# A change to a kernel

A Trainium2 kernel in raw Bass. Each change is traced through the code before it is run; then its result is given, and at the end why.

## The inputs

From the reference program:

~~~python
kernel_name = 'mk_xattn_ffn_d1_seqx_r2_1de055'
~~~

The reference program's inputs, by name, type and shape:

~~~text
x: float32 [2, 1024, 2048]
pos_BxS: int32 [2, 1024]
ctx_1024: float32 [2, 2048, 512]
L0_xattn_attn_read_w: float32 [512, 3, 4]
L0_xattn_attn_read_g: float32 [1536]
L0_xattn_attn_read_b: float32 [1536]
L0_xattn_qkv_w: float32 [3, 512, 512]
L0_xattn_attn_wod_w: float32 [520, 512]
L0_xattn_attn_wab_w: float32 [112, 512]
L0_xattn_attn_wab_b: float32 [112]
L0_xattn_attn_du_w: float32 [512, 8]
L0_xattn_attn_du_b: float32 [512]
L0_xattn_mlp_read_w: float32 [512, 2, 4]
L0_xattn_mlp_read_g: float32 [1024]
L0_xattn_mlp_read_b: float32 [1024]
L0_xattn_mlp_wod_w: float32 [520, 2048]
L0_xattn_mlp_wab_w: float32 [112, 2048]
L0_xattn_mlp_wab_b: float32 [112]
L0_xattn_mlp_du_w: float32 [512, 8]
L0_xattn_mlp_du_b: float32 [512]
L0_ffn_weight_q: int32 [2048, 2048]
L0_ffn_scale: float32 [2048, 32]
L0_ffn_zp: float32 [2048, 32]
L0_ffn_bias: float32 [2048]
~~~

## The kernel

This version passes the check below. Parts that the changes do not touch are left out, as marked.

~~~python
import math
from contextlib import ExitStack
import numpy as np
import concourse.bass as bass
from concourse import mybir
F32 = mybir.dt.float32
F32R = mybir.dt.float32r
I32 = mybir.dt.int32
BF16 = mybir.dt.bfloat16
ALU = mybir.AluOpType
ACT = mybir.ActivationFunctionType
AX = mybir.AxisListType.X
ds = bass.ds
P = 128
# ... lines 15 to 27 left out
TILES = T // P
# ... lines 29 to 82 left out
    def sb(name, shape, dt=F32):
        return ctx.enter_context(nc.sbuf_tensor(tag + name, shape, dt))
# ... lines 85 to 94 left out
    sb, ps, sem = allocators(nc, ctx, "c_")
# ... lines 96 to 126 left out
    sb, _, _ = allocators(nc, ctx, "v_")
# ... lines 128 to 132 left out
        sb, ps, sem = allocators(nc, ctx, "s1_")
# ... lines 134 to 270 left out
        sb, ps, sem = allocators(nc, ctx, "s1_")
# ... lines 272 to 559 left out
        sb, ps, sem = allocators(nc, ctx, "s2_")
# ... lines 561 to 807 left out
        sb, ps, sem = allocators(nc, ctx, "s3_")
# ... lines 809 to 890 left out
        sb, _, sem = allocators(nc, ctx, "s3_")
# ... lines 892 to 1324 left out
        sb, ps, sem = allocators(nc, ctx, "s5_")
# ... lines 1326 to 1374 left out
        sb, _, sem = allocators(nc, ctx, "s5_")
# ... lines 1376 to 1611 left out
                    outs = pa[:, p, O0:B0].rearrange("p (s r) -> p s r", r=RH)
                    pool.wait_ge(gate_ok, count(s - 2, 1, 1))
                    if (s - 3).exists():
                        pool.wait_ge(sub_ok, count(s - 3, 2, 1))
                    pool.tensor_tensor(slots(g[:]), spread(outs.unsqueeze(1), P, C - 1, HS, RH),
                                       rows16(gate[:, 3], C - 1), ALU.mult).then_inc(g_ok, 1)
                    if (s - 3).exists():
                        pool.wait_ge(prod_ok, count(s - 3, 1, 1))
                    pool.tensor_tensor(t[:, C - 1].rearrange("p (s r) -> p s r", r=RH), outs,
                                       spread(pa[:, p, K0:].unsqueeze(1), P, HS, RH), ALU.mult).then_inc(g_ok, 1)
                    pool.wait_ge(g_ok, count(s - 2, 2, 2))
                    pool.wait_ge(h_in[p], dma_count(s - 2, 2, 1))
                    pool.tensor_tensor(cells(t[:, 0:C - 1]), planes(hin[:, p], blocks=True)[:, 0:C - 1], cells(g[:]),
                                       ALU.subtract).then_inc(t_ok, 1)
                def body(s, p, live):
                    if live(0):
                        lo_y(s, p, 0)
                        lo_y(s, p, 1)
                    if live(2):
                        gates(s, p)
                        gains(s, p)
                steps(pool, TILES, LAST, 2, body, LAST + 1)
            @block.vector
            def _(dve):
                def update(s, q):
                    dve.wait_ge(bar_ok, count(s - 3, 1, 1))
                    dve.wait_ge(t_ok, count(s - 3, 1, 1))
                    dve.tensor_tensor(flat(psAB[:]), flat(psAB[:]), flat(t[:]), ALU.mult).then_inc(prod_ok, 1)
                    dve.wait_ge(prod_ok, count(s - 3, 1, 1))
                    dve.tensor_tensor(flat(psAB[:, 0:C - 1]), flat(psAB[:, 0:C - 1]), flat(g[:]), ALU.add)\
                       .then_inc(sub_ok, 1)
                    dve.wait_ge(h_in[q], dma_count(s - 3, 2, 1))
                    dve.tensor_tensor(psAB[:, C - 1].rearrange("p (t j) -> p t j", j=HD),
                                      psAB[:, C - 1].rearrange("p (t j) -> p t j", j=HD),
                                      planes(hin[:, q], blocks=True)[:, C - 1], ALU.add).then_inc(sub_ok, 1)
                    dve.wait_ge(sub_ok, count(s - 3, 2, 2))
                    dve.wait_ge(xin_in, dma_count(s - 3, 1, 1))
                    if (s - 5).exists():
                        dve.wait_ge(xn_ok, count(s - 5, 1, 1))
                        dve.wait_ge(st_out[q], dma_count(s - 5, 2, 1))
                    dve.tensor_tensor(res[:, q], flat(psAB[:]), xin[:], ALU.add).then_inc(res_ok, 1)
                def statistics(s, q):
                    dve.wait_ge(res_ok, count(s - 3, 1, 1))
                    for j in range(4):
                        dve.bn_stats(nst[:, j], res[:, q, j * 512:(j + 1) * 512]).then_inc(st_e, 1)
                    dve.wait_ge(st_e, count(s - 3, 5, 4))
                    if (s - 4).exists():
                        dve.wait_ge(ln_e, count(s - 4, 4, 4))
                    dve.sem_inc(k["settled"], 1)
                    dve.bn_aggr(st[:, 0:2], nst[:]).then_inc(st_e, 1)
                def gates(s, p):
                    if (s - 3).exists():
                        dve.wait_ge(res_ok, count(s - 3, 1, 1))
                    dve.wait_ge(sp_e, count(s - 2, 4, 4))
                    dve.scalar_tensor_tensor(psAB[:, C - 1], psT[1][:], 0.0, sp_[:, 0:H], ALU.max, ALU.add)\
                       .then_inc(delta_ok, 1)
                    dve.wait_ge(den_ok, count(s - 2, 1, 1))
                    dve.reciprocal(gate[:, 2], gate[:, 1]).then_inc(inv_ok, 1)
                    dve.wait_ge(delta_ok, count(s - 2, 1, 1))
                    delta = psAB[:, C - 1].rearrange("p (s r) -> p s r", r=RH)
                    dve.tensor_tensor(slots(psAB[:, 0:C - 1]), spread(delta.unsqueeze(1), P, C - 1, HS, RH),
                                      rows16(gate[:, 0], C - 1), ALU.mult).then_inc(ab_ok, 1)
                def body(s, p, live):
                    if live(3):
                        update(s, 1 - p)
                    if live(2):
                        gates(s, p)
                    if live(3):
                        statistics(s, 1 - p)
                steps(dve, TILES, LAST, 2, body, LAST + 1)
def build_mlp(nc, io, k):
    CH = 4
    NC_ = TILES // CH
    with ExitStack() as ctx:
        sb, ps, sem = allocators(nc, ctx, "s4_")
        RR = 4
        xh = sb("m_xh", [P, TILES, 2 * KH, P], F32R)
        xl = sb("m_xl", [P, TILES, 2 * KH, P], F32R)
        raw = sb("m_raw", [P, RR, 2 * KH, P])
        wraw = sb("m_wraw", [P, 2, 2 * KH, P])
# ... lines 1692 to 1698 stand in the diff
        x_hi, x_lo = sem("x_hi"), sem("x_lo")
        w_in = [sem(f"w_in{p}") for p in range(2)]
        w_hi, w_lo = sem("w_hi"), sem("w_lo")
        mm_g, mm_u = sem("mm_g"), sem("mm_u")
        sil_ok, mo_ok = sem("sil_ok"), sem("mo_ok")
        mo_out = [sem(f"mo_out{p}") for p in range(2)]
        with nc.Block() as block:
            @block.sync
            def _(sp):
                def load_weights(s, p):
                    if (s - 2).exists():
                        sp.wait_ge(w_lo, count(s - 2, 1, 1))
                    sp.sem_inc(k["settled"], 1)
                    sp.dma_start(wraw[:, p].rearrange("p t j -> p (t j)"),
                                 io["wmlp"][ds(s.at(), 1)].rearrange("o p f -> (o p) f")).then_inc(w_in[p], 16)
                def load_reads(s, p, live):
                    if not live(0):
                        return
                    if (s - RR).exists():
                        sp.wait_ge(x_lo, count(s - RR, 1, 1))
                    sp.sem_inc(k["settled"], 1)
                    sp.dma_start(raw[:, p].rearrange("p t j -> p (t j)"),
                                 io["giT"][ds(s.at(), 1)].rearrange("o p f -> (o p) f")).then_inc(r_in[p], 16)
                def body(s, p, live):
                    if live(0) and not (s.reg is None and s.off < 2):
                        load_weights(s, p)
                    if live(2):
                        sp.wait_ge(mo_ok, count(s - 2, NC_, NC_))
                        sp.sem_inc(k["settled"], 1)
                        dst = io["mlpT"].rearrange("t p (m j) -> p t m j", j=P)[:, :, ds((s - 2).at(), 1), :]
                        dst = dst.rearrange("p t o j -> p t (o j)")
                        sp.dma_start(dst, mo[:, p].rearrange("p c (t j) -> p (c t) j", j=P)).then_inc(mo_out[p], 16)
                for i in range(2):
                    load_weights(Step(None, i, KM), i)
                steps(sp, TILES, RR, RR, load_reads)
                steps(sp, KM, 2, 2, body)
                for p in range(2):
                    sp.wait_ge(mo_out[p], 16 * KM // 2)
            @block.scalar
            def _(act):
                def hi_x(s, p, live):
                    act.wait_ge(r_in[p], dma_count(s, RR, 1))
                    dst = xh[:].rearrange("p t k j -> p (t k j)")[:, ds(s.at(2 * KH * P), 2 * KH * P)]
                    act.activation(dst, raw[:, p].rearrange("p k j -> p (k j)"), ACT.Copy).then_inc(x_hi, 1)
                def split(s, p):
                    act.wait_ge(w_in[p], dma_count(s, 2, 1))
                    if (s - 2).exists():
                        act.wait_ge(mm_u, count(s - 2, NC_, NC_))
                    act.activation(wh[:, p], wraw[:, p], ACT.Copy).then_inc(w_hi, 1)
                def body(s, p, live):
                    if live(0) and not (s.reg is None and s.off < 2):
                        split(s, p)
                    if live(1):
                        for c in range(NC_):
                            act.wait_ge(mm_g, count(s - 1, NC_, c + 1))
                            if c >= 2:
                                act.wait_ge(mo_ok, count(s - 1, NC_, c - 1))
                            else:
                                if (s - 2).exists():
                                    act.wait_ge(mo_ok, count(s - 2, NC_, c + 3))
                            act.activation(sil[:, c % 2], psG[c][:], ACT.Silu).then_inc(sil_ok, 1)
                for i in range(2):
                    split(Step(None, i, KM), i)
                steps(act, TILES, 0, RR, hi_x)
                steps(act, KM, 1, 2, body)
            @block.tensor
            def _(pe):
                def body(s, p, live):
                    for c in range(NC_):
                        if c == 0:
                            pe.wait_ge(w_hi, count(s, 1, 1))
                            pe.wait_ge(w_lo, count(s, 1, 1))
                        if s.reg is None and s.off == 0:
                            pe.wait_ge(x_lo, CH * (c + 1))
                        for side, bank, done, freed in ((0, psG, mm_g, sil_ok), (1, psU, mm_u, mo_ok)):
                            if (s - 1).exists():
                                pe.wait_ge(freed, count(s - 1, NC_, c + 1))
                            for i in range(KH):
                                kt = side * KH + i
                                for w, x in ((wh, xh), (wh, xl), (wl, xh)):
                                    mm = pe.matmul(bank[c][:], w[:, p, kt], x[:, CH * c:CH * (c + 1), kt],
# ... lines 1780 to 1784 left out
            def _(dve):
# ... lines 1786 to 1794 left out
                def body(s, p, live):
                    if live(0) and not (s.reg is None and s.off < 2):
                        split(s, p)
                    if live(1):
                        if (s - 3).exists():
                            dve.wait_ge(mo_out[1 - p], dma_count(s - 3, 2, 1))
                        for c in range(NC_):
                            dve.wait_ge(sil_ok, count(s - 1, NC_, c + 1))
                            dve.wait_ge(mm_u, count(s - 1, NC_, c + 1))
                            dve.tensor_tensor(mo[:, 1 - p, c], psU[c][:], sil[:, c % 2], ALU.mult).then_inc(mo_ok, 1)
# ... lines 1805 to 1834 left out
        sb, ps, sem = allocators(nc, ctx, "s6_")
# ... lines 1836 to 2062 left out
~~~

## The check

Each version is built for the chip and then run in the instruction-level simulator with its race detector on. The run must end, and the outputs must be finite and agree with the reference within bounds. A version can fail by a data race, a semaphore race, a deadlock, NaN or inf, wrong values, a read of memory that it has not written, or a refusal by the build. The simulator fills memory that was never written with NaN and refuses most reads of bytes that still belong to an earlier tile. The race detector takes semaphore waits and drains, with what follows from them, as order. Queue order serves between TensorE's matmuls and transposes, except in the row-tile case below; on another engine it does not order a compute instruction's write after an earlier compute instruction's read, whatever the distance. It also counts as data races, when nothing orders them, two engines on one PSUM bank and 32-partition quadrant, reads included; two matmuls from different row tiles of one tiling mode into one bank and quadrant; and two Pool instructions in which different Q7 cores both read or both write the same 16 partitions, the cores being counted from each operand's start partition. A wait on an engine's compute instruction covers its earlier compute instructions. Most reads of SBUF or PSUM bytes last written under another tensor's name are refused, padding included.

## Change 1, to the kernel above

~~~diff
--- before.py
+++ after.py
@@ -1692,7 +1692,7 @@
         wh = sb("m_wh", [P, 2, 2 * KH, P], F32R)
         wl = sb("m_wl", [P, 2, 2 * KH, P], F32R)
         sil = sb("m_sil", [P, 2, CH * P])
-        mo = sb("m_mo", [P, 2, NC_, CH * P])
+        mo = nc.alloc_sbuf_tensor_at("m_mo", [P, 2, NC_, CH * P], F32, offset=16512 + 24000)
         psG = [ps(f"m_psG{i}", [P, CH * P]) for i in range(NC_)]
         psU = [ps(f"m_psU{i}", [P, CH * P]) for i in range(NC_)]
         r_in = [sem(f"r_in{p}") for p in range(RR)]
~~~

### Trace

1. One hunk, in `build_mlp`. `mo = sb("m_mo", [P, 2, NC_, CH * P])` becomes `nc.alloc_sbuf_tensor_at("m_mo", [P, 2, NC_, CH * P], F32, offset=16512 + 24000)`. Shape, F32 type and later uses of `mo` stay. The SBUF address becomes fixed at byte 40512 of each partition, outside the stacked allocator. No semaphore, PSUM bank or loop index changes.

2. Size of `mo`. `CH = 4`, and `NC_ = TILES // CH`. `psG` and `psU` take 2·`NC_` banks of 2 KiB, so eight banks cap `NC_` at 4. With `NC_ = 4`, `TILES = 16`, and each partition holds 2·4·512·4 = 16384 bytes. The range is 40512 to 56896. This fits well below the roughly 208 KiB usable per partition, so space alone causes no trouble. F32 at 40512 is a multiple of 4, hence aligned.

3. Neighbours. `xh` is `[P, TILES, 2 * KH, P]` F32R: 16·2·KH·128·4 = 16384·KH bytes, and `xl` has the same size. Allocated after them come `raw` (4096·KH), `wraw`, `wh` and `wl` (2048·KH each), then `sil` (4096). The value of KH and the bytes held by the `c_` allocations are left out. The literal 16512 reads as a low stack base, which is an inference.

4. Does 40512 miss the stage's own buffers? With base 16512 and KH = 2, `xh` spans 16512 to 49280 and `xl` 49280 to 82048. Each `xh` tile takes 2048 bytes, so 40512 falls 24000/2048 = 11.7 tiles into `xh`. With KH = 1, `xh` ends at 32896 and `xl` spans 32896 to 49280, so `mo` starts 7616/1024 = 7.4 tiles into `xl` and then crosses `raw` and weight buffers. A base moved up by a few KiB still leaves the overlap. Only a persistent block reaching beyond 56896 would avoid these tensors, and then `mo` would lie on that block.

5. First trips, KH = 2. The PE at s = 0 takes c = 0 after `pe.wait_ge(x_lo, CH * (c + 1))`, that is 4, and raises `mm_g` and `mm_u` to 1. ACT waits `mm_g` ≥ 1 and writes `sil[:, 0]`. DVE at s = 1, p = 1 waits `sil_ok` ≥ 1 and `mm_u` ≥ 1, then writes `mo[:, 0, 0]`, bytes 40512 to 42560, inside `xh` tiles 11 and 12. For c = 3 the PE still reads `x[:, CH * c:CH * (c + 1), kt]`, tiles 12 to 15. Is that read ordered with the write? The write has waited only for chunk 0. The PE's c = 3 has no wait on `mo_ok` at s = 0, since `(s - 1).exists()` is false. Neither direction is ordered.

6. With KH = 1, `mo[:, 0, 0]` covers bytes in `xl` tiles 7 to 9. The PE reads tile 7 in chunk 1 and tiles 8 and 9 in chunk 2, for `(wh, xl)`. Again the DVE waits cover only chunk 0. The conflict has the same form.

7. Middle trip. At s = 1 the PE waits `mo_ok` only before the `psU` side, count(0, 4, c + 1). Its `psG` side at c reads `xh` and `xl` after `sil_ok` alone, and all x tiles are reread for every weight step. DVE's `mo` writes for later c remain concurrent with them. In the last trip the same pattern holds for every s below KM, with `mo` halves 0 and 1 alternating; half 1 reaches bytes 48704 to 56896.

8. Could the `mo` semaphores protect the bytes? `mo_ok` releases `psU` and the store, while `mo_out` guards reuse of `mo` by DVE. None says that the PE has finished `xh` or `xl`. The engines are independent processors joined only by semaphores, as the Trainium skill's architecture overview says, so nothing else orders them.

9. A second fault follows: x tiles reread by the PE at s = 1 were last written under `m_mo`, so the read is of another tensor's bytes, and values would be destroyed. The DVE `x_lo` code is left out, so its own ordering against `mo` is not judged.

10. Ranking. An unordered DVE write against PE reads exists already during s = 0, on either schedule; the stale-name read comes with it or later at s = 1. A builder refusal of overlapping fixed addresses cannot be established from the lines. The forecast is a data race between `m_mo` writes and matmul reads of the x operands, with the foreign-bytes read as the nearest alternative.

Verdict before the run: it fails with a data race (chance of passing: 6 in 100).

### Result

The version failed with a data race.

~~~text
RaceCondition: Single-core race (core 0)
WRITE(m_mo_7159) without proper synchronization with prior op READ(s4_m_xh) which is PE instruction #4487, but this WRITE is only synchronized with PE instructions through #4484.
Prior Instruction I-7453 :  PE Matmult out=[dt.float32@s4_m_psG1_set:[[512, 128], [1, 512]]] in=[dt.float32r@s4_m_xh_set+4096:[[16384, 128], [1024, 4], [1, 128]], dt.float32r@s4_m_wl_set:[[2048, 128], [1, 128]]] start_tensor_calc=False stop_tensor_calc=False tile_size=(128, 128) tile_position=(0, 0) 
Current Instruction I-7939 : DVE TensorTensor wait:S[s4_mm_u]>=1 out=[dt.float32@m_mo_7159_set:[[4096, 128], [1, 512]]] in=[dt.float32@s4_m_psU0_set:[[512, 128], [1, 512]], dt.float32@s4_m_sil_set:[[1024, 128], [1, 512]]] op=AluOpType.mult  update:S[s4_mo_ok]++1
~~~

## Trying a fix

Steps 4 and 5 found it: the DVE write of `mo[:, 0, 0]` waits for `mm_u` ≥ 1, while PE #4487, the `s4_m_xh` read at +4096 for `psG1`, is chunk 1. Strides 16384 and 2048 set KH = 4. The repair needs a disjoint fixed range.

~~~diff
--- before.py
+++ after.py
@@ -1693,5 +1693,5 @@
         wl = sb("m_wl", [P, 2, 2 * KH, P], F32R)
         sil = sb("m_sil", [P, 2, CH * P])
-        mo = nc.alloc_sbuf_tensor_at("m_mo", [P, 2, NC_, CH * P], F32, offset=16512 + 24000)
+        mo = nc.alloc_sbuf_tensor_at("m_mo", [P, 2, NC_, CH * P], F32, offset=200 * 1024)
         psG = [ps(f"m_psG{i}", [P, CH * P]) for i in range(NC_)]
         psU = [ps(f"m_psU{i}", [P, CH * P]) for i in range(NC_)]
~~~

The stage's stacked tensors total 176128 bytes. The reported overlap puts `xh` below byte 26176, because chunk 1 begins 16384 into it and `mo[:, 0, 0]` ends at 42560. The stack therefore ends below 202304, under 204800. `mo` ends at 221184, inside 229376. The risk is scratch or another fixed tensor at the top; the literal 16512 suggests that the scratch lies at the bottom, so passing is likely. Chance of passing: 84 in 100.

The patched version passed the check.

The run confirms that the fixed range 204800 to 221184 clears the race and that the build accepts it; the patched version was not run on a chip. The patch cures the fault by separation, adds no wait and still uses a fixed address, at another offset. The bound 202304 rests on a guess that the allocator packs in printed order. That the scratch lies at the bottom is also a guess, which the pass does not prove.

## Why change 1 failed

The deciding rule comes from the message: a write must be synchronized with the earlier read of its bytes. The Trainium skill's architecture overview adds that engines are ordered only through semaphores. Before the change, `sb(...)` gave `mo` its own bytes, so no such wait was needed. On a chip the failing version is harmed too: later weight steps reread x bytes that products have overwritten.

The trace in hindsight. The forecast was right. Steps 4 and 5 decided it: the overlap with the x operands, and a DVE write that had waited only for chunk 0. Step 5's "inside `xh` tiles 11 and 12" holds only for its assumed KH = 2: KH is 4, so on base 16512 (likely, not printed) they are tiles 5 and 6, and the reported read is in chunk 1, not "c = 3". Step 6's `xl` case rests on KH = 1 and did not occur. Step 7's "after `sil_ok` alone" is false at c = 0, where `w_hi` and `w_lo` are awaited too, and at later c, where PE has already passed the `mo_ok` wait of chunk c - 1; the `mo` writes of chunk c and later stay unordered. Step 8's "nothing else orders them" is too wide: the wait on `mm_u` does order the write of `mo[:, 0, 0]` after the chunk 0 reads of that weight step, but not after the reported read in chunk 1. Steps 3 and 4 guessed the base, and step 4 tried values of KH, which is left out. The result settles KH, `NC_` = 4 and that the build accepted the overlap. Step 9's overwritten x tiles follow from the same placement, but the failing run stopped at the race and reported no such read.

To carry over. When a stack-allocated buffer gets a fixed SBUF address, compare its byte range with every buffer live in that stage, then, where ranges overlap, ask whether the old contents are still needed and whether the existing waits order the accesses of both buffers to those bytes.
